# A change to a kernel

A Trainium2 kernel in raw Bass. Each change is traced through the code before it is run; then its result is given, and at the end why.

## The inputs

From the reference program:

~~~python
kernel_name = 'mk_metaformer_d2_conv_nchw128_r2_895375'
~~~

The reference program's inputs, by name, type and shape:

~~~text
x: float32 [8, 64, 112, 112]
L0_conv_wq: float32 [32, 64]
L0_conv_wk: float32 [32, 64]
L0_conv_wv: float32 [32, 64]
L0_conv_wo: float32 [64, 32]
L0_conv_bn_gamma: float32 [64]
L0_conv_bn_beta: float32 [64]
L0_conv_bn_mean: float32 [64]
L0_conv_bn_var: float32 [64]
L0_ffn_router_w: float32 [64, 8]
L0_ffn_router_b: float32 [8]
L0_ffn_expert_w: float32 [8, 64, 64]
L0_ffn_expert_b: float32 [8, 64]
L1_conv_pos: float32 [1, 64, 8, 8]
L1_conv_W_in: float32 [64, 256]
L1_conv_conv_w: float32 [128, 4]
L1_conv_conv_b: float32 [128]
L1_conv_W_xproj: float32 [128, 36]
L1_conv_W_dt: float32 [4, 128]
L1_conv_b_dt: float32 [128]
L1_conv_A_log: float32 [128, 16]
L1_conv_Dp: float32 [128]
L1_conv_W_out: float32 [128, 64]
L1_ffn_gate_w: float32 [32, 64]
L1_ffn_gate_b: float32 [32]
L1_ffn_weight1: float32 [32, 65, 256]
L1_ffn_weight2: float32 [32, 257, 64]
~~~

## The kernel

This version passes the check below. Parts that the changes do not touch are left out, as marked.

~~~python
from contextlib import ExitStack
import concourse.bass as bass
from concourse import mybir
F32 = mybir.dt.float32
BF16 = mybir.dt.bfloat16
U32 = mybir.dt.uint32
ALU = mybir.AluOpType
ACT = mybir.ActivationFunctionType
AX = mybir.AxisListType
P = 128
C = 64
WIN = 7
# ... lines 13 to 15 left out
WS = 8
ST = WS * WS
CONV = 4
NS = 16
RK = 4
DI = 128
# ... lines 22 to 37 left out
def program(nc, x, wq, wk, wv, wo, gamma, beta, mean, var, router_w, router_b, expert_w, expert_b,
            pos, w_in, conv_w, conv_b, w_xproj, w_dt, b_dt, a_log, d_skip, w_out,
            gate_w, gate_b, weight1, weight2, out, x2, x3, logits, tokens):
    B, _, H, W = x.shape
    HW = H * W
    NP = B // 2
    TA = WIN * W
# ... lines 45 to 47 left out
    NWB = W // WS
# ... lines 49 to 55 left out
    with ExitStack() as top:
        def sbuf(name, shape, dt=F32, on=top):
            return on.enter_context(nc.sbuf_tensor(name, shape, dt))
        def psum(name, shape, dt=F32, on=top):
            return on.enter_context(nc.psum_tensor(name, shape, dt))
# ... lines 61 to 79 left out
        shift = sbuf("shift", [P, P])
        w_router = sbuf("w_router", [P, 2 * NE])
        b_router = sbuf("b_router", [P, NE])
        rank8 = sbuf("rank8", [P, NE])
        w_exp = sbuf("w_exp", [P, NE, P])
        b_exp = sbuf("b_exp", [48, P])
        b_exp3 = sbuf("b_exp3", [48, 3, P], BF16)
# ... lines 87 to 93 stand in the diff
        wdt = sbuf("wdt", [RK, DI])
        w_dt_full = sbuf("w_dt_full", [P, DI])
        dt_bias = sbuf("dt_bias", [P, 1])
        decay = sbuf("decay", [P, 4, 4])
# ... lines 98 to 109 left out
        with ExitStack() as st:
# ... lines 111 to 120 left out
            w_in_t = sbuf("w_in_t", [P, 2 * DI], on=st)
            taps = sbuf("taps", [P, DI, CONV], on=st)
# ... lines 123 to 162 left out
            with nc.Block() as block:
                @block.sync
                def _(sp):
                    sp.wait_ge(zeroed, 8)
                    for dst, src in loads:
                        with nc.allow_non_contiguous_dma(reason="small weights, once"):
                            sp.dma_start(dst, src).then_inc(loaded, 16)
                    sp.wait_ge(loaded, 16 * len(loads))
                @block.gpsimd
                def _(pool):
                    g = nc.gpsimd
                    n = [0]
                    def link(ins):
                        n[0] += 1
                        ins.then_inc(masks, 1)
                        pool.wait_ge(masks, n[0])
# ... lines 179 to 204 left out
                def _(pe):
# ... lines 206 to 210 left out
                    nc.tensor.matmul(pd[:, 0:DI], wx4[:], wdt[:], start=True, stop=True).then_inc(prods, 1)
                @block.vector
                def _(dve):
# ... lines 214 to 224 left out
                    def link(ins):
                        n[0] += 1
                        ins.then_inc(dves, 1)
                        dve.wait_ge(dves, n[0])
# ... lines 229 to 233 left out
                    for c0 in (0, C):
                        s = slice(c0, c0 + C)
                        link(v.tensor_scalar(w_qk[s, s], pq[s, 0:C], float(C // 2) ** -0.5, None, ALU.mult))
                        link(v.tensor_tensor(w_vo[s, s], pv[s, 0:C], inv_row[s, :], ALU.mult))
                    link(v.tensor_copy(b_exp3[:, 0, :], b_exp[:]))
                    link(v.tensor_tensor(rest[:], b_exp[:], b_exp3[:, 0, :], ALU.subtract))
                    link(v.tensor_copy(b_exp3[:, 1, :], rest[:]))
                    link(v.tensor_tensor(rest2[:], rest[:], b_exp3[:, 1, :], ALU.subtract))
                    link(v.tensor_copy(b_exp3[:, 2, :], rest2[:]))
                    for i in range(2):
# ... lines 244 to 250 stand in the diff
                        link(v.tensor_copy(w_bc[:, part, :], wx[:, RK:RK + 2 * NS]))
                    link(v.tensor_reduce(fold[:], fold4[:].rearrange("p n j -> p j n"), AX.X, ALU.add))
                    link(v.tensor_scalar(skip[:], ident[:], skip_col[:, 0:1], None, ALU.mult))
        def phase_a():
            HALF = SA // SLOTS
            with ExitStack() as st:
                def sb(name, shape, dt=F32):
                    return [sbuf(f"{name}{i}", shape, dt, st) for i in range(SLOTS)]
                xt = sb("a_x", [P, TA])
                sq = sb("a_sq", [P, TA])
# ... lines 261 to 268 left out
                xn = sb("a_xn", [P, TA])
# ... lines 270 to 281 left out
                def sems(name, turn=1):
                    return new_sems("a_" + name, SLOTS, turn)
                pads_zero = new_sem("a_pads")
                x_loaded, stored = sems("loaded", 16), sems("stored", 16)
                xc_ready, sq_ready, var_ready, ln_ready, rstd_ready = (sems(n) for n in ("xc", "sq", "var", "ln", "rstd"))
                xw_ready = sems("xw", 2)
                t_ready, ts_ready, score_ready, max_ready, sub_ready, exp_ready, sum_ready, rec_ready, prob_ready = (
                    sems(n) for n in ("t", "ts", "score", "max", "sub", "exp", "sum", "rec", "prob"))
                tr_ready, pt_ready, v_ready, vw_ready, o_ready, x1_ready = (
                    sems(n) for n in ("tr", "pt", "v", "vw", "o", "x1"))
                xc2_ready, sq2_ready, var2_ready, ln2_ready, rstd2_ready, xn_ready = (
                    sems(n) for n in ("xc2_", "sq2_", "var2_", "ln2_", "rstd2_", "xn"))
                rout_ready, expl_ready, gtr_ready, gt_ready = (sems(n) for n in ("rout", "expl", "gtr", "gt"))
                small = sems("small", SMALL)
                gate_ready, xg_ready, moe_ready = (sems(n, NE) for n in ("gate", "xg", "moe"))
                acc_ready, res_ready = sems("acc"), sems("res")
                nc.all_engine_barrier()
                def win(t):
                    return t[:].rearrange("p (r w c) -> p r w c", r=WIN, c=WIN)
                def by_win(t):
                    return t[:, :, 0:WT].rearrange("p w (r c) -> p r w c", r=WIN)
                with nc.Block() as block:
                    @block.sync
                    def _(sp):
                        for k in range(NP):
                            with sp.Fori(0, HALF) as j:
                                it = j + (k * HALF + 1)
                                for s in range(SLOTS):
                                    at = (j * SLOTS + s) * TA
                                    sp.wait_ge(x1_ready[s], it)
                                    sp.dma_start(xt[s][:], x_v[k, :, bass.ds(at, TA)]).then_inc(x_loaded[s], 16)
                                for s in range(SLOTS):
                                    at = (j * SLOTS + s) * TA
                                    sp.wait_ge(res_ready[s], it + 1)
                                    sp.dma_start(x2[:, bass.ds(at + k * HW, TA)], res[s][:]).then_inc(stored[s], 16)
                        for s in range(SLOTS):
                            sp.wait_ge(stored[s], 16 * (NP * HALF + 1))
                    @block.gpsimd
                    def _(pool):
                        for s in range(SLOTS):
                            nc.gpsimd.memset(xw[s][:], 0.0).then_inc(pads_zero, 1)
                            nc.gpsimd.memset(pr[s][:], 0.0).then_inc(pads_zero, 1)
                    @block.scalar
                    def _(act):
                        a = nc.scalar.activation
                        nc.scalar.preload_act_table_set("natural_log_exp_and_others")
                        act.wait_ge(pads_zero, 2 * SLOTS)
                        with act.Fori(1, NP * HALF + 1) as it:
                            for s in range(SLOTS):
                                act.wait_ge(xc_ready[s], it + 1)
                                a(sq[s][:], pa[s][:, 0:TA], ACT.Square).then_inc(sq_ready[s], 1)
                            for s in range(SLOTS):
                                act.wait_ge(var_ready[s], it + 1)
                                a(sq[s][:], pb[s][:, 0:TA], ACT.Ln, bias=eps_6[:]).then_inc(ln_ready[s], 1)
                            for s in range(SLOTS):
                                act.wait_ge(ln_ready[s], it + 1)
                                a(sq[s][:], sq[s][:], ACT.Exp, scale=-0.5).then_inc(rstd_ready[s], 1)
# ... lines 339 to 347 left out
                            for s in range(SLOTS):
                                act.wait_ge(xc2_ready[s], it + 1)
                                a(sq[s][:], pa[s][:, 0:TA], ACT.Square).then_inc(sq2_ready[s], 1)
                            for s in range(SLOTS):
                                act.wait_ge(var2_ready[s], it + 1)
                                a(sq[s][:], pb[s][:, 0:TA], ACT.Ln, bias=eps_bn[:]).then_inc(ln2_ready[s], 1)
                            for s in range(SLOTS):
                                act.wait_ge(ln2_ready[s], it + 1)
                                a(sq[s][:], sq[s][:], ACT.Exp, scale=-0.5).then_inc(rstd2_ready[s], 1)
# ... lines 357 to 364 left out
                    def _(dve):
                        v = nc.vector
                        dve.wait_ge(pads_zero, 2 * SLOTS)
                        with dve.Fori(1, NP * HALF + 1) as it:
                            for s in range(SLOTS):
                                dve.wait_ge(rstd_ready[s], it + 1)
                                for side in range(2):
                                    ws = slice(side * (NWA // 2), (side + 1) * (NWA // 2))
                                    v.tensor_tensor(by_win(xw[s][:, side::2, :]), win(pa[s][:, 0:TA])[:, :, ws], win(sq[s])[:, :, ws],
                                                    ALU.mult).then_inc(xw_ready[s], 1)
# ... lines 375 to 453 left out
                            for s in range(SLOTS):
                                chain(s, 12)
                                v.tensor_tensor(o1[s][:], o1[s][:], o2[s][:], ALU.add).then_inc(small[s], 1)
                            for s in range(SLOTS):
                                chain(s, 13)
                                v.tensor_tensor(o1[s][:], o1[s][:], ex[s][:], ALU.mult).then_inc(small[s], 1)
                            for s in range(SLOTS):
                                chain(s, 14)
                                v.tensor_reduce(g1[s][:], o1[s][:], AX.X, ALU.add).then_inc(small[s], 1)
# ... lines 463 to 465 left out
                            for s in range(SLOTS):
                                chain(s, 16)
                                v.tensor_tensor(o1[s][:], o1[s][:], wide(s), ALU.mult).then_inc(small[s], 1)
# ... lines 469 to 480 left out
                            for x in range(NE):
                                for s in range(SLOTS):
# ... lines 483 to 485 left out
                                    v.tensor_tensor(xg[2 * s + x % 2][:], xn[s][:], pb[s][:, 0:TA], ALU.mult).then_inc(xg_ready[s], 1)
                            for s in range(SLOTS):
                                dve.wait_ge(acc_ready[s], it + 1)
                                dve.wait_ge(stored[s], 16 * it)
                                v.tensor_tensor(res[s][:], pa[s][:, 0:TA], x1[s][:], ALU.add).then_inc(res_ready[s], 1)
                    @block.tensor
                    def _(pe):
                        mm = nc.tensor.matmul
                        pe.wait_ge(pads_zero, 2 * SLOTS)
# ... lines 495 to 498 left out
                        with pe.Fori(1, NP * HALF + 1) as it:
# ... lines 500 to 503 left out
                            for s in range(SLOTS):
                                pe.wait_ge(sq_ready[s], it + 1)
                                strip(pb[s], average[:], sq[s]).then_inc(var_ready[s], 1)
# ... lines 507 to 512 left out
                            for s in range(SLOTS):
                                pe.wait_ge(pads_zero, 2 * SLOTS)
# ... lines 515 to 533 left out
                            for s in range(SLOTS):
                                pe.wait_ge(pads_zero, 2 * SLOTS)
# ... lines 536 to 547 left out
                            for s in range(SLOTS):
                                pe.wait_ge(sq2_ready[s], it + 1)
                                strip(pb[s], average[:], sq[s]).then_inc(var2_ready[s], 1)
                            for s in range(SLOTS):
                                pe.wait_ge(xn_ready[s], it + 1)
# ... lines 553 to 578 left out
                            for s in range(SLOTS):
                                for n in range(3):
                                    for a, b in banks(TA):
                                        last = mm(pa[s][:, a:b], b_exp3[:, n, :], gt[s][:, a:b], start=False, stop=(n == 2))
                                last.then_inc(acc_ready[s], 1)
        def phase_b():
# ... lines 585 to 601 stand in the diff
                if core == -1:
                    c = ahead.index(name)
                elif core == 0 and kind == FIRST:
                    c = len(ahead) + first_turn.index((0, name))
                elif kind == LAST:
                    c = len(ahead) - len(final) + TURN * (N - 1) + last_turn.index((core, name))
# ... lines 608 to 611 left out
            with ExitStack() as st:
                def sb(name, shape, dt=F32):
                    return sbuf("b_" + name, shape, dt, st)
                def ring(name, n):
                    return [sb(f"{name}{i}", [P, TB]) for i in range(n)]
                def sem(name, turn=1):
                    return new_sem("b_" + name, turn)
                def sems(name, n=2, turn=1):
                    return [sem(f"{name}{i}", turn) for i in range(n)]
                xt = sb("x", [P, TB])
# ... lines 622 to 628 stand in the diff
                xl = sb("xl", [P, TB])
                lg = sb("lg", [2 * EC, TB])
                tok = sb("tok", [P, TB])
                gate = ring("gate", 2)
# ... lines 633 to 645 left out
                hh = ring("h", RA)
                hc = ring("hc", RC)
                ww = [psum(f"b_w{i}", [P, 2 * BANK], F32, st) for i in range(NW)]
                yy = psum("b_y", [P, 2 * BANK], F32, st)
# ... lines 650 to 658 stand in the diff
                    sems(n) for n in ("high", "mid", "parts", "skip", "yz"))
                a_ready, h_ready = (sems(n, RA, TILES // RA) for n in ("a", "h"))
                b_ready = sems("b", RB, TILES // RB)
                hc_ready = sems("hc", RC, TILES // RC)
                gate1_ready = sem("gate1")
                folded = sem("fold", 8)
                sq2_ready, rstd2_ready, xl_ready = (sem(n) for n in ("sq2", "rstd2", "xl"))
                nc.all_engine_barrier()
                def win(t):
                    return t[:, 0:TB].rearrange("p (r w c) -> p r w c", r=WS, c=WS)
# ... lines 669 to 696 left out
                with nc.Block() as block:
                    @block.sync
                    def _(sp):
                        def turn(it, kind):
                            p = it - 1
                            if kind != LAST:
                                sp.wait_ge(sq_ready, it + 1)
# ... lines 704 to 714 stand in the diff
                            for i in range(2):
# ... lines 716 to 726 stand in the diff
                    @block.gpsimd
                    def _(pool):
                        def tile(t, i, it, kind):
                            s = UNIT * i + t
# ... lines 731 to 734 left out
                            nc.gpsimd.tensor_tensor(hc[s % RC][:], hh[s % RA][:], ct[t // 4 % 2][:], ALU.mult).then_inc(hc_ready[s % RC], 1)
                        def products(i, o):
                            pool.wait_ge(dt_ready[i], o + 1)
                            nc.gpsimd.tensor_tensor(dtu[i][:], dt[i][:], u[i][:], ALU.mult).then_inc(dtu_ready[i], 1)
                            pool.wait_ge(dtu_ready[i], o + 1)
                            first = dt[i][:].rearrange("p (w t) -> p w t", t=ST)[:, :, 0]
                            nc.gpsimd.tensor_tensor(first, first, resets[:], ALU.add).then_inc(reset_ready[i], 1)
                        def turn(it, kind):
# ... lines 743 to 753 stand in the diff
                        with pool.Fori(2, N) as it:
                            turn(it, MIDDLE)
                        turn(N, LAST)
                    @block.scalar
                    def _(act):
                        a = nc.scalar.activation
                        def move(core, name, it, kind, dst, func=ACT.Copy, rows=P, cols=slice(0, TB), **more):
                            w = wait_made(act, core, name, it, kind)
                            a(dst, w[0:rows, cols], func, **more).then_inc(read(core, name, it, kind), 1)
                        def move_spread(core, b, name, it, kind, i, cur):
                            if cur is not None:
                                s = UNIT * i + 12 + b
                                act.wait_ge(a_ready[s % RA], used(cur, s, RA) + 1)
                            move(core, f"{name}dt{b}", it, kind, dts[b][:])
                            if cur is not None:
                                act.wait_ge(b_ready[s % RB], used(cur, s, RB) + 1)
                            move(core, f"{name}du{b}", it, kind, dus[b][:])
                        def move_block(core, name, m, it, kind, i, cur):
                            if cur is not None:
                                s = UNIT * i + 4 * (m - 2) + 3
                                if name[-2:] in ("nB", "B1", "B2", "B3"):
                                    act.wait_ge(b_ready[s % RB], used(cur, s, RB) + 1)
                                else:
# ... lines 777 to 783 stand in the diff
                            a(xc[:], w[:, 0:TB], ACT.Copy).then_inc(read(core, "xc", it, kind), 1)
                        def norm_ends(core, it, kind, names):
                            steps = {"var": (sq, eps_6, rstd_ready), "var2": (sq2, eps_bn, rstd2_ready)}
                            for name in names:
                                move(core, name, it, kind, steps[name][0][:], ACT.Ln, bias=steps[name][1][:])
                            for name in names:
                                wait_moved(act, core, name, it, kind)
                                a(steps[name][0][:], steps[name][0][:], ACT.Exp, scale=-0.5).then_inc(steps[name][2], 1)
# ... lines 792 to 808 left out
                        def softplus_end(o):
                            for i in range(2):
                                act.wait_ge(e_ready[i], o + 1)
                                a(dtu[i][:], dtu[i][:], ACT.Ln, bias=one_col[:]).then_inc(l_ready[i], 1)
# ... lines 813 to 816 left out
                        def final_norm_start(core, it, kind):
                            w = wait_made(act, core, "xc2", it, kind)
                            a(sq2[:], w[:, 0:TB], ACT.Square).then_inc(sq2_ready, 1)
                            a(xl[:], w[:, 0:TB], ACT.Copy).then_inc(read(core, "xc2", it, kind), 1)
# ... lines 821 to 826 left out
                        def core(i, it, kind):
                            prepares = i == 1 and kind != LAST
                            norms = i == 0 and kind != LAST
                            finals = i == 0 and kind != FIRST
                            here = (i, it, kind)
                            for t in range(UNIT):
# ... lines 833 to 837 left out
                                if t == 0:
                                    move_spread(i, 3, "", it, kind, i - 1, it)
                                if t == 1:
                                    move_block(i, "B1", 1, it, kind, i, it)
                                if t == 2:
# ... lines 843 to 849 stand in the diff
                                    norm_start(*here, it + 1)
                                if t == 8 and finals:
# ... lines 852 to 876 stand in the diff
                        norm_start(*here, 1)
                        norm_ends(*here, ["var"])
                        silus(*here, 1)
                        softplus_start(*here, 1)
# ... lines 881 to 888 stand in the diff
                            core(i, 1, FIRST)
                        with act.Fori(2, N) as it:
                            for i in range(2):
                                core(i, it, MIDDLE)
                        for i in range(2):
                            core(i, N, LAST)
                        final_norm_start(2, N, LAST)
# ... lines 896 to 898 left out
                    def _(dve):
                        v = nc.vector
                        def inputs(t, i, it, kind):
# ... lines 902 to 905 left out
                            v.tensor_tensor(bb[s % RB][:], dus[t % 4][:], bt[t // 4 % 2][:], ALU.mult).then_inc(b_ready[s % RB], 1)
                        def scan(s, it):
# ... lines 908 to 910 left out
                            v.tensor_tensor_scan(hh[s % RA][:], aa[s % RA][:], bb[s % RB][:], 0.0,
                                                 ALU.mult, ALU.add).then_inc(h_ready[s % RA], 1)
                        def norm(core, it, kind, o, seq_free):
                            dve.wait_ge(rstd_ready, o + 1)
                            wait_moved(dve, core, "xc", it, kind)
                            v.tensor_tensor(xc[:], xc[:], sq[:], ALU.mult).then_inc(xn_ready, 1)
# ... lines 917 to 925 stand in the diff
                            v.tensor_tensor(dt[i][:], dt[i][:], dtu[i][:], ALU.add).then_inc(dt_ready[i], 1)
                        def low_parts(i, o, cur):
                            h = slice(C, P)
# ... lines 929 to 937 left out
                        def gated(i, o, rows):
# ... lines 939 to 941 left out
                            v.tensor_tensor(yz[i][:], yy[:, 0:TB], gate[i][:], ALU.mult).then_inc(yz_ready[i], 1)
# ... lines 943 to 946 left out
                        def residual(core, it, kind, o):
# ... lines 948 to 950 left out
                            v.tensor_tensor(win(x3s), seqs(w), win(xr), ALU.add).then_inc(read(core, "out", it, kind), 1)
                        def final_norm(core, it, kind, o):
                            dve.wait_ge(rstd2_ready, o + 1)
                            wait_moved(dve, core, "xc2", it, kind)
                            v.tensor_tensor(xl[:], xl[:], sq2[:], ALU.mult).then_inc(xl_ready, 1)
                        def core(i, it, kind):
                            finals = kind != FIRST and i == 0
                            here = (i, it, kind)
                            for t in range(UNIT):
                                s = UNIT * i + t
# ... lines 961 to 980 stand in the diff
                            low_parts(i, 1, (-1, 0, FIRST))
                        for i in range(2):
                            core(i, 1, FIRST)
                        with dve.Fori(2, N) as it:
# ... lines 985 to 993 left out
                    def _(pe):
                        mm = nc.tensor.matmul
# ... lines 996 to 998 left out
                            return ww[w]
                        def strip(core, name, it, kind, weight, src, rows=slice(0, P)):
                            w = product(core, name, it, kind)
# ... lines 1002 to 1012 stand in the diff
                            pe.wait_ge(x_loaded, 16 * o + 16)
                            strip(core, "xc", it, kind, center[:], xt)
                        def norm_end(core, it, kind, o):
# ... lines 1016 to 1026 stand in the diff
                                strip(core, f"pre{i}", it, kind, w_dt_full[:], u[i])
                        def xps(core, it, kind):
                            for i in range(2):
                                strip(core, f"xp{i}", it, kind, w_bc[:].rearrange("p a n -> p (a n)"), u[i])
                        def spread_block(core, b, name, it, kind, i, o):
                            if o is not None:
                                pe.wait_ge(reset_ready[i], o + 1)
                            strip(core, f"{name}dt{b}", it, kind, spread[:, b, :], dt[i])
                            strip(core, f"{name}du{b}", it, kind, spread[:, b, :], dtu[i])
                        def state_block(core, name, m, it, kind, i, o=None):
                            if o is not None:
                                pe.wait_ge(parts_ready[i], o + 1)
                            strip(core, name, it, kind, rows_bc[:, m, :], parts[i])
                        def skip_start(i, it):
                            pe.wait_ge(yz_ready[1 - i], it + i)
                            for lo, hi in banks(TB):
                                last = mm(yy[:, lo:hi], skip[:], u[i][:, lo:hi], start=True, stop=False)
                            last.then_inc(skip_ready[i], 1)
# ... lines 1045 to 1054 left out
                        def out(core, it, kind, o):
                            for i in range(2):
                                pe.wait_ge(yz_ready[i], o + 1)
                            w = product(core, "out", it, kind)
                            for lo, hi in banks(TB):
                                for i in range(2):
                                    last = mm(w[C * i:C * i + C, lo:hi], w_out_t[:], yz[i][:, lo:hi], start=True, stop=True)
                            last.then_inc(made[place(core, "out", it, kind)[0]], 1)
# ... lines 1063 to 1076 left out
                        def core(i, it, kind):
                            prepares = i == 1 and kind != LAST
                            norms = i == 0 and kind != LAST
                            finals = i == 0 and kind != FIRST
                            n, o, here = 1 - i, it + i, (i, it, kind)
                            for t in range(UNIT):
# ... lines 1083 to 1086 left out
                                if t == 2:
                                    state_block(i, "C1", 5, it, kind, i)
                                    if prepares:
                                        conv(*here, 0, o)
                                if t == 3:
                                    if not (kind == FIRST and i == 0):
                                        fold_row(1 - i, it - (1 - i), 3)
# ... lines 1094 to 1105 stand in the diff
                                    fold_row(i, it, 0)
                                    if finals:
                                        final_norm_start(*here, it - 1)
                                if t == 8:
                                    if norms:
                                        norm_end(*here, it + 1)
                                    if finals:
# ... lines 1113 to 1117 left out
                                if t == 10:
                                    state_block(i, "C3", 7, it, kind, i)
                                    if prepares:
                                        xps(*here)
                                if t == 11:
                                    fold_row(i, it, 1)
                                    if finals:
# ... lines 1125 to 1135 stand in the diff
                        here = (-1, 0, FIRST)
                        norm_start(*here, 1)
                        norm_end(*here, 1)
                        conv(*here, 0, 1)
                        conv(*here, 1, 1)
                        gates(*here)
# ... lines 1142 to 1149 stand in the diff
                            core(i, 1, FIRST)
                        with pe.Fori(2, N) as it:
                            for i in range(2):
                                core(i, it, MIDDLE)
                        for i in range(2):
                            core(i, N, LAST)
                        fold_row(1, N, 3)
# ... lines 1157 to 1160 left out
        def phase_c():
# ... lines 1162 to 1165 left out
            with ExitStack() as st:
                def sb(name, shape, dt=F32):
                    return sbuf("c_" + name, shape, dt, st)
                def sem(name, turn=0):
                    return new_sem("c_" + name, turn)
# ... lines 1171 to 1197 left out
                w_loaded, l_loaded, zeroed, top_ready, neg_ready, exp_ready, e8_ready, taken = (
                    sem(n) for n in ("wl", "ll", "zero", "top", "neg", "exp", "e8", "taken"))
                chain, idx_ready, gathered, pooled, tr_ready, px_ready, h_ready, gelu_ready = (
                    sem(n) for n in ("chain", "idx", "gath", "pooled", "tr", "px", "h", "gelu"))
                o_ready, ot_ready, or_ready, mix_ready, g_ready = (sem(n) for n in ("o", "ot", "or", "mix", "gr"))
                x_loaded, stored = ([sem(f"{n}{i}", 16) for i in range(2)] for n in ("xl", "st"))
                y_prod, y_ready = ([sem(f"{n}{i}", 1) for i in range(2)] for n in ("yp", "yr"))
                nc.all_engine_barrier()
                DV = 6 + TOPK
                for tile in range(B // IMG):
# ... lines 1208 to 1213 left out
                    with nc.Block() as block:
                        @block.sync
                        def _(sp):
                            for kk in range(IMG // 2):
                                at = (b0 // 2 + kk) * HW
                                sp.dma_start(lt[2 * EC * kk:2 * EC * (kk + 1), :], logits[:, at:at + HW]).then_inc(l_loaded, 16)
                            if tile == 0:
                                sp.dma_start(w1[:], weight1.rearrange("e d h -> d e h")).then_inc(w_loaded, 16)
# ... lines 1222 to 1225 left out
                                sp.dma_start(w2b[:], weight2[:, HID:HID + 1, :].rearrange("e a o -> a e o")).then_inc(w_loaded, 16)
                            for kk, n in turns:
                                k = b0 // 2 + kk
                                with sp.Fori(0, n) as j:
                                    for s in range(2):
                                        at = (j * 2 + s) * CK
                                        done = j + (tile * per + kk * half + 1)
                                        sp.wait_ge(y_ready[s], done)
                                        sp.dma_start(xs[s][:], x3[:, bass.ds(at + k * HW, CK)]).then_inc(x_loaded[s], 16)
                                    for s in range(2):
                                        at = (j * 2 + s) * CK
                                        done = j + (tile * per + kk * half + 1)
                                        sp.wait_ge(y_ready[s], done + 1)
                                        sp.dma_start(out_v[k, :, bass.ds(at, CK)], ys[s][:]).then_inc(stored[s], 16)
                            for s in range(2):
                                sp.wait_ge(stored[s], 16 * (per * (tile + 1) + 1))
# ... lines 1242 to 1256 left out
                        def _(dve):
# ... lines 1258 to 1268 left out
                            v.tensor_scalar(neg[:], top[:, 0:1], -1.0, None, ALU.mult).then_inc(neg_ready, 1)
                            n = [tile * DV]
                            def link(ins):
                                n[0] += 1
                                ins.then_inc(chain, 1)
                                dve.wait_ge(chain, n[0])
# ... lines 1275 to 1306 left out
                        def _(pe):
                            mm = nc.tensor.matmul
# ... lines 1309 to 1365 left out
~~~

## The check

Each version is built for the chip and then run in the instruction-level simulator with its race detector on. The run must end, and the outputs must be finite and agree with the reference within bounds. A version can fail by a data race, a semaphore race, a deadlock, NaN or inf, wrong values, a read of memory that it has not written, or a refusal by the build. The simulator fills memory that was never written with NaN and refuses most reads of bytes that still belong to an earlier tile. The race detector takes semaphore waits and drains, with what follows from them, as order. Queue order serves between TensorE's matmuls and transposes, except in the row-tile case below; on another engine it does not order a compute instruction's write after an earlier compute instruction's read, whatever the distance. It also counts as data races, when nothing orders them, two engines on one PSUM bank and 32-partition quadrant, reads included; two matmuls from different row tiles of one tiling mode into one bank and quadrant; and two Pool instructions in which different Q7 cores both read or both write the same 16 partitions, the cores being counted from each operand's start partition. A wait on an engine's compute instruction covers its earlier compute instructions. Most reads of SBUF or PSUM bytes last written under another tensor's name are refused, padding included.

## Change 1, to the kernel above

~~~diff
--- before.py
+++ after.py
@@ -87,7 +87,7 @@
         pick = sbuf("pick", [48, NE, P], BF16)
         pos_t = sbuf("pos_t", [P, ST])
         w_z = sbuf("w_z", [P, 2, DI])
-        w_conv = sbuf("w_conv", [P, 2, CONV, DI])
+        w_conv = sbuf("w_conv", [P, 2, CONV // 2, DI])
         conv_bias = sbuf("conv_bias", [P, 1])
         wx = sbuf("wx", [P, RK + 2 * NS])
         wx4 = sbuf("wx4", [RK, P])
@@ -244,7 +244,8 @@
                         q = slice(C * i, C * i + C)
                         link(v.tensor_copy(w_z[q, i, :], w_in_t[q, DI:2 * DI]))
                         for k in range(CONV):
-                            link(v.tensor_tensor(w_conv[q, i, k, :], w_in_t[q, 0:DI], taps[q, :, k], ALU.mult))
+                            q = slice(C * ((i + k // 2) % 2), C * ((i + k // 2) % 2) + C)
+                            link(v.tensor_tensor(w_conv[q, i, k % 2, :], w_in_t[q, 0:DI], taps[q, :, k], ALU.mult))
                     link(v.tensor_copy(w_dt_full[:], pd[:, 0:DI]))
                     link(v.tensor_scalar(decay[:], decay[:], -1.0, -1e-12, ALU.mult, ALU.min))
                     for part in range(4):
@@ -585,17 +586,18 @@
             N = NP * SB
             final = ("out", "xc2", "var2", "lgp", "tok0", "tok1")
             ahead = ("xc", "var", "conv0", "conv1", "z0", "z1", "pre0", "pre1", "xp0", "xp1",
-                     "ndt0", "ndu0", "ndt1", "ndu1", "nB", "ndt2", "ndu2", "nC")
-            core0 = ("dt3", "du3", "B1", "C1", "out", "B2", "C2", "xc", "xc2", "var", "var2", "B3", "C3",
-                     "lgp", "tok0", "tok1", "ndt0", "ndu0", "ndt1", "ndu1", "nB", "ndt2", "ndu2", "nC")
+                     "ndt0", "ndu0", "nB", "ndt1", "ndu1", "ndt2", "ndu2", "nC")
+            core0 = ("dt3", "du3", "B1", "C1", "B2", "C2", "out", "xc", "xc2", "var", "var2", "B3", "C3",
+                     "lgp", "tok0", "tok1", "ndt0", "ndu0", "nB", "ndt1", "ndu1", "ndt2", "ndu2", "nC")
             core1 = ("dt3", "du3", "B1", "C1", "conv0", "conv1", "z0", "z1", "B2", "C2", "pre0", "pre1", "B3", "C3",
-                     "xp0", "xp1", "ndt0", "ndu0", "ndt1", "ndu1", "nB", "ndt2", "ndu2", "nC")
+                     "xp0", "xp1", "ndt0", "ndu0", "nB", "ndt1", "ndu1", "ndt2", "ndu2", "nC")
             whole = [(0, n) for n in core0] + [(1, n) for n in core1]
             first_turn = [(0, n) for n in core0 if n not in final]
             last_turn = ([(0, n) for n in core0 if n not in ("xc", "var")] +
                          [(1, n) for n in core1 if n not in ahead] + [(2, n) for n in final])
             TURN = len(whole)
             NW = 3
+            SL = NWB * (CONV - 1 + ST)
             assert TURN % NW == 0 and N >= 3
             MIDDLE, FIRST, LAST = "middle", "first", "last"
             def place(core, name, it, kind):
@@ -622,7 +624,7 @@
                 xr = sb("xr", [P, TB])
                 sq = sb("sq", [P, TB])
                 xc = sb("xc", [P, TB])
-                seq = sb("seq", [P, NWB, CONV - 1 + ST])
+                seq = [sb(f"seq{i}", [P, NWB, CONV - 1 + ST]) for i in range(2)]
                 resets = sb("resets", [P, NWB])
                 x3s = sb("x3s", [P, TB])
                 sq2 = sb("sq2", [P, TB])
@@ -650,9 +652,11 @@
                 pads_zero = sem("pads", 0)
                 x_loaded, xr_loaded, x3_stored, lg_stored = (sem(n, 16) for n in ("loaded", "xrl", "x3st", "lgst"))
                 tok_stored = sem("tokst", 32)
+                shifted = sem("shifted", 32)
                 made = sems("made", NW)
                 moved = sems("moved", NW)
-                sq_ready, rstd_ready, xn_ready, seq_ready = (sem(n) for n in ("sq", "rstd", "xn", "seq"))
+                sq_ready, rstd_ready, xn_ready = (sem(n) for n in ("sq", "rstd", "xn"))
+                seq_ready = sems("seq")
                 abs_ready, e_ready, l_ready, dt_ready, dtu_ready, reset_ready = (
                     sems(n) for n in ("abs", "e", "l", "dt", "dtu", "reset"))
                 high_ready, mid_ready, parts_ready, skip_ready, yz_ready = (
@@ -704,11 +708,24 @@
                                 sp.dma_start(xt[:], x2[:, bass.ds((p + 1) * TB, TB)]).then_inc(x_loaded, 16)
                             if kind != FIRST:
                                 store(0, it, kind)
+                            if kind != LAST:
+                                shift_seq(it + 1)
+                            if kind != FIRST:
+                                store_rest(0, it, kind)
                             sp.dma_start(xr[:], x2[:, bass.ds(p * TB, TB)]).then_inc(xr_loaded, 16)
+                        def shift_seq(o):
+                            sp.wait_ge(seq_ready[0], o + 1)
+                            sp.wait_ge(seq_ready[1], o + 1)
+                            for i in range(2):
+                                flat = seq[i][:].rearrange("p w t -> p (w t)")
+                                sp.dma_start(flat[C * (1 - i):C * (1 - i) + C, 0:SL - 2],
+                                             flat[C * i:C * i + C, 2:SL]).then_inc(shifted, 16)
                         def store(core, it, kind):
                             p = it - 2
                             wait_moved(sp, core, "out", it - (core == 2), kind)
                             sp.dma_start(x3[:, bass.ds(p * TB, TB)], x3s[:]).then_inc(x3_stored, 16)
+                        def store_rest(core, it, kind):
+                            p = it - 2
                             wait_moved(sp, core, "lgp", it - (core == 2), kind)
                             sp.dma_start(logits[:, bass.ds(p * TB, TB)], lg[:]).then_inc(lg_stored, 16)
                             wait_moved(sp, core, "tok1", it - (core == 2), kind)
@@ -716,11 +733,13 @@
                                 sp.dma_start(tokens_v[i, :, bass.ds(p * NCH, NCH), :],
                                              tok[:].rearrange("p (n i c) -> p n i c", i=2, c=C)[:, :, i, :]).then_inc(tok_stored, 16)
                         sp.dma_start(xt[:], x2[:, 0:TB]).then_inc(x_loaded, 16)
+                        shift_seq(1)
                         turn(1, FIRST)
                         with sp.Fori(2, N) as it:
                             turn(it, MIDDLE)
                         turn(N, LAST)
                         store(2, N + 1, LAST)
+                        store_rest(2, N + 1, LAST)
                         sp.wait_ge(x3_stored, 16 * (N + 1))
                         sp.wait_ge(lg_stored, 16 * (N + 1))
                         sp.wait_ge(tok_stored, 32 * (N + 1))
@@ -743,11 +762,12 @@
                             for i in range(2):
                                 for t in range(UNIT):
                                     tile(t, i, it, kind)
-                                    if i and kind != LAST and t in (11, 13):
-                                        products((t - 11) // 2, it + 1)
-                        nc.gpsimd.memset(seq[:], 0.0).then_inc(pads_zero, 1)
+                                    if i and kind != LAST and t in (10, 12):
+                                        products((t - 10) // 2, it + 1)
+                        for i in range(2):
+                            nc.gpsimd.memset(seq[i][:], 0.0).then_inc(pads_zero, 1)
                         nc.gpsimd.memset(resets[:], RESET).then_inc(pads_zero, 1)
-                        pool.wait_ge(pads_zero, 2)
+                        pool.wait_ge(pads_zero, 3)
                         for i in range(2):
                             products(i, 1)
                         turn(1, FIRST)
@@ -777,7 +797,7 @@
                                     act.wait_ge(hc_ready[s % RC], used(cur, s, RC) + 1)
                             move(core, name, it, kind, (bt if "B" in name else ct)[m % 2][:])
                         def norm_start(core, it, kind, o):
-                            act.wait_ge(seq_ready, o)
+                            act.wait_ge(seq_ready[1], o)
                             act.wait_ge(parts_ready[1], o)
                             w = wait_made(act, core, "xc", it, kind)
                             a(sq[:], w[:, 0:TB], ACT.Square).then_inc(sq_ready, 1)
@@ -843,7 +863,7 @@
                                     move_block(i, "C1", 1, it, kind, i, it)
                                 if t == 7 and prepares:
                                     silus(*here, it + 1)
-                                if t == 6 + i:
+                                if t == 5 + 2 * i:
                                     move_block(i, "B2", 2, it, kind, i, it)
                                     move_block(i, "C2", 2, it, kind, i, it)
                                 if t == 7 and norms:
@@ -852,25 +872,25 @@
                                     final_norm_start(*here)
                                 if t == 9 and i == 0:
                                     norm_ends(*here, ["var"] * norms + ["var2"] * finals)
-                                if t == 9 and prepares:
+                                if t == 8 and prepares:
                                     softplus_start(*here, it + 1)
                                 if t == 9:
+                                    if prepares:
+                                        softplus_end(it + 1)
                                     move_block(i, "B3", 3, it, kind, i, it)
                                 if t == 10:
                                     move_block(i, "C3", 3, it, kind, i, it)
                                     if prepares:
-                                        softplus_end(it + 1)
                                         high_parts(*here)
                                 if t == 12 and finals:
                                     final_moves(*here, it - 1)
                                 if kind == LAST and i:
                                     continue
-                                if t == 13:
+                                if t == 14:
                                     move_spread(i, 0, "n", it, kind, i, it)
-                                if t == 14:
-                                    move_spread(i, 1, "n", it, kind, i, it)
                                     move_block(i, "nB", 4, it, kind, i, it)
                                 if t == 15:
+                                    move_spread(i, 1, "n", it, kind, i, it)
                                     move_spread(i, 2, "n", it, kind, i, it)
                                     move_block(i, "nC", 4, it, kind, i, it)
                         here = (-1, 0, FIRST)
@@ -881,8 +901,8 @@
                         softplus_end(1)
                         high_parts(*here)
                         move_spread(-1, 0, "n", 0, FIRST, 0, None)
+                        move_block(-1, "nB", 0, 0, FIRST, 0, None)
                         move_spread(-1, 1, "n", 0, FIRST, 0, None)
-                        move_block(-1, "nB", 0, 0, FIRST, 0, None)
                         move_spread(-1, 2, "n", 0, FIRST, 0, None)
                         move_block(-1, "nC", 0, 0, FIRST, 0, None)
                         for i in range(2):
@@ -917,9 +937,11 @@
                             dve.wait_ge(xn_ready, o + 1)
                             if seq_free:
                                 wait_moved(dve, before(0, it, kind)[0], "z1", *before(0, it, kind)[1:])
-                            v.tensor_tensor(seq[:, :, CONV - 1:].rearrange("p w (r c) -> p r w c", c=WS), win(xc),
-                                            pos_t[:].rearrange("p (r c) -> p r c", c=WS).unsqueeze(2).broadcast_to([P, WS, NWB, WS]),
-                                            ALU.add).then_inc(seq_ready, 1)
+                            for i in range(2):
+                                q = slice(C * i, C * i + C)
+                                v.tensor_tensor(seq[i][q, :, CONV - 1:].rearrange("p w (r c) -> p r w c", c=WS), win(xc)[q],
+                                                pos_t[q].rearrange("p (r c) -> p r c", c=WS).unsqueeze(2).broadcast_to([C, WS, NWB, WS]),
+                                                ALU.add).then_inc(seq_ready[i], 1)
                         def steps(i, o, cur):
                             dve.wait_ge(l_ready[i], o + 1)
                             wait_moved(dve, cur[0], f"pre{i}", *cur[1:])
@@ -961,20 +983,21 @@
                                 inputs(t, *here)
                                 if not (kind == FIRST and s == 0):
                                     scan(s - 1, it)
-                                if t == 4 and not (kind == FIRST and i == 0):
+                                if t == 3 and not (kind == FIRST and i == 0):
                                     gated(1 - i, it - 1 + i, 8 * it + 4 * i)
                                 if t == 5 and i == 0:
                                     gate_over(it, kind)
-                                if t == 6 and finals:
+                                if t == 5 and finals:
                                     residual(*here, it - 1)
                                 if t == 10 and i == 0 and kind != LAST:
                                     norm(*here, it + 1, True)
                                 if t == 11 and finals:
                                     final_norm(*here, it - 1)
+                                if t in (10, 11) and i and kind != LAST:
+                                    steps(t - 10, it + 1, here)
                                 if t in (11, 12) and i and kind != LAST:
-                                    steps(t - 11, it + 1, here)
                                     low_parts(t - 11, it + 1, here)
-                        dve.wait_ge(pads_zero, 2)
+                        dve.wait_ge(pads_zero, 3)
                         norm(-1, 0, FIRST, 1, False)
                         for i in range(2):
                             steps(i, 1, (-1, 0, FIRST))
@@ -1002,11 +1025,11 @@
                             for lo, hi in banks(TB):
                                 last = mm(w[rows, lo:hi], weight, src[:, lo:hi], start=True, stop=True)
                             last.then_inc(made[place(core, name, it, kind)[0]], 1)
-                        def windows(core, name, it, kind, weights, shifts):
+                        def windows(core, name, it, kind, src, weights, shifts):
                             w = product(core, name, it, kind)
                             for lo, hi in banks(TB):
                                 for n, (weight, shift) in enumerate(zip(weights, shifts)):
-                                    last = mm(w[:, lo:hi], weight, seq[:, lo // ST:hi // ST, shift:shift + ST],
+                                    last = mm(w[:, lo:hi], weight, src[:, lo // ST:hi // ST, shift:shift + ST],
                                               start=(n == 0), stop=(n == len(weights) - 1))
                             last.then_inc(made[place(core, name, it, kind)[0]], 1)
                         def norm_start(core, it, kind, o):
@@ -1016,11 +1039,11 @@
                             pe.wait_ge(sq_ready, o + 1)
                             strip(core, "var", it, kind, average[:], sq)
                         def conv(core, it, kind, i, o):
-                            pe.wait_ge(seq_ready, o + 1)
-                            windows(core, f"conv{i}", it, kind, [w_conv[:, i, k, :] for k in range(CONV)], range(CONV))
+                            pe.wait_ge(shifted, 32 * o + 32)
+                            windows(core, f"conv{i}", it, kind, seq[i], [w_conv[:, i, k, :] for k in range(CONV // 2)], range(CONV // 2))
                         def gates(core, it, kind):
                             for i in range(2):
-                                windows(core, f"z{i}", it, kind, [w_z[:, i, :]], [CONV - 1])
+                                windows(core, f"z{i}", it, kind, seq[i], [w_z[:, i, :]], [CONV - 1])
                         def pres(core, it, kind):
                             for i in range(2):
                                 wait_moved(pe, core, f"conv{i}", it, kind)
@@ -1094,12 +1117,13 @@
                                     if prepares:
                                         conv(*here, 1, o)
                                         gates(*here)
-                                if t == 5 and finals:
-                                    out(*here, it - 1)
+                                if t == 5:
+                                    state_block(i, "B2", 2, it, kind, i)
+                                    state_block(i, "C2", 6, it, kind, i)
+                                    if finals:
+                                        out(*here, it - 1)
                                 if t == 6:
                                     skip_start(i, it)
-                                    state_block(i, "B2", 2, it, kind, i)
-                                    state_block(i, "C2", 6, it, kind, i)
                                     if norms:
                                         norm_start(*here, it + 1)
                                 if t == 7:
@@ -1125,11 +1149,10 @@
                                         final_products(*here, it - 1)
                                 if t == 13 and not (kind == LAST and i):
                                     spread_block(i, 0, "n", it, kind, n, o)
-                                if t == 14 and not (kind == LAST and i):
-                                    spread_block(i, 1, "n", it, kind, n, None)
                                     state_block(i, "nB", 0, it, kind, n, o)
                                 if t == 15:
                                     if not (kind == LAST and i):
+                                        spread_block(i, 1, "n", it, kind, n, None)
                                         spread_block(i, 2, "n", it, kind, n, None)
                                         state_block(i, "nC", 4, it, kind, n)
                                     fold_row(i, it, 2)
@@ -1142,8 +1165,8 @@
                         pres(*here)
                         xps(*here)
                         spread_block(-1, 0, "n", 0, FIRST, 0, 1)
+                        state_block(-1, "nB", 0, 0, FIRST, 0, 1)
                         spread_block(-1, 1, "n", 0, FIRST, 0, None)
-                        state_block(-1, "nB", 0, 0, FIRST, 0, 1)
                         spread_block(-1, 2, "n", 0, FIRST, 0, None)
                         state_block(-1, "nC", 4, 0, FIRST, 0)
                         for i in range(2):
~~~

### Trace

1. The hunks, in order.
   - `w_conv` halves its tap axis, and the setup loop fills both 64-row halves through a redefined `q`.
   - The product lists `ahead`, `core0` and `core1` are reordered (`nB` before `ndt1`, `B2 C2` before `out`), and `SL` is added.
   - `seq` becomes two buffers, `shifted` (32 a turn) is added and `seq_ready` becomes a pair.
   - SP gains `shift_seq`, and `store` is split into `store` and `store_rest`.
   - Pool moves `products` to t = 10, 12 and does three memsets (`pads_zero` 3).
   - ACT waits on `seq_ready[1]` and moves `B2/C2`, `softplus_*`, `nB` and spread 1 to other values of t.
   - DVE writes `seq[i]` per half, `gated` goes to t = 3, `residual` to t = 5, and `steps` to 10, 11.
   - PE's `windows` takes a source, `conv` waits on `shifted`, `B2/C2` go to t = 5 ahead of `out` and `skip_start`, and `nB` goes to t = 13.

2. Weights. For i = 0, k = 0, 1 give q = rows 0..63 and k = 2, 3 give rows 64..127; for i = 1 the halves swap. The old loop already read `w_in_t` and `taps` on both halves, so both are loaded. Each i still makes four `link` calls, and `w_z` is written before `q` is redefined. All 128 rows of every `w_conv[:, i, k]` slab are written.

3. Shift data. `flat[..., 0:SL - 2]` takes `flat[..., 2:SL]` from the other half. Conv reads offsets 0..64 per window; in the last window offset 64 is flat index SL-67+64 = SL-3, the last one copied. The z window reads 3..66. The two uncopied elements hold the memset zero, and w_z is meant to be nonzero only on rows q, as before. The values are finite and the taps line up.

4. Does the shift race or miscount? `shifted` starts at 32, by analogy with `x_loaded` (turn 16, first wait 32). Two DMAs of 16 bring it to 64 at o = 1, which is `32 * o + 32`. The Trainium skill's page on DMA says only the full increment means landed, and PE waits for both in full. The overwrite of `seq` follows the wait on `z1` moved, which follows PE's conv and gates, which follow `shifted`. This is ordered both ways.

5. SP order. Turn it waits for `seq_ready` ≥ it+2, which `norm(*here, it + 1, True)` gives at DVE core 0, t = 10. `store_rest` and the `xr` load come after; `xr` is next read in turn it+1. No cycle shows here. `norm_start` on ACT waits on `seq_ready[1]`, the last of DVE's reads of `xc`, so that hand-over holds.

6. DVE operands. `seq[i][q]`, `win(xc)[q]` and `pos_t[q]` all start at partition 0 or 64 together. Legal, same quadrant.

7. Product order against the lists. Core 0 on PE: B2, C2, out at t = 5, xc at 6, xc2 at 7, var, var2 at 8. Both cores: ndt0, ndu0, nB at 13, then ndt1, ndu1, ndt2, ndu2, nC at 15. The lists agree. `ahead` keeps 18 names and each core 24, so `TURN` stays 48, a multiple of 3.

8. Slot reuse in core 0. The order is dt3 du3 B1 C1 B2 C2 out over three slots. B2 reuses du3's slot, C2 B1's, out C1's; ACT moves those at t = 0, 1, 2. `out` also needs `yz_ready` of both sequences, the last from `gated(1)` at DVE t = 3, which needs `fold_row(..., 3)` at PE t = 3. ACT's C2 move at t = 5 needs Pool's tile 3, hence `scan(3)` at DVE t = 4, after `gated`. No wait runs backwards.

9. Slot reuse in core 1. The order is dt3 du3 B1 C1 conv0 conv1 z0 z1 B2 C2, positions 0 to 9. z1 (7) reuses conv0's slot (4), B2 (8) conv1's (5), C2 (9) z0's (6). PE issues conv0 at t = 2, conv1, z0, z1 at t = 3, then B2 and C2 at t = 5, and only at t = 6 `skip_start(i, it)`. So B2 cannot be written until conv1 has been moved, and that now stands ahead of `skip_start(1, it)`.

10. What does moving conv1 need? `pres` runs `wait_moved(pe, core, f"conv{i}", it, kind)` and then feeds `u[i]` to `pre{i}`, so the move of conv1 is the step that writes `u[1]` for turn it+1. Yet `skip_start(1, it)` reads `u[1]` of the present turn: `mm(yy[:, lo:hi], skip[:], u[i][:, lo:hi], ...)`, and increments `skip_ready[1]`. The write must follow that read. The body of `silus` is left out, but a passing version must order it, and `skip_ready` is the semaphore that signals it.

11. Was the old order free of this? Old PE: conv0, conv1, z0, z1, then at t = 6 `skip_start`, then B2. Only z1 stood ahead of `skip_start`, and it needs conv0 moved into `u[0]`, whose skip ran in core 0. So `skip_start(1)` could run, ACT could then move conv1, and B2 followed.

12. New order, turn 1, core 1, `prepares` true. PE makes conv0, conv1, z0; ACT reaches `silus` at t = 7 and moves conv0; PE makes z1 and then stops at B2, waiting for conv1 moved. ACT stops before conv1's move, waiting for `skip_start(1, 1)`. PE has that instruction behind B2 on its in-order queue. Could DVE or Pool release it? `skip_start`'s own wait, `yz_ready[0]` ≥ 2, is met by `gated(0)` at DVE t = 3, but PE never gets there. ACT's own B2 move also stands after `silus` at t = 7. The cycle closes in the first turn on every schedule.

13. Rest. Pool's `products(0)` after tile 10 needs `steps(0)` at DVE t = 10, before `scan(10)` at t = 11; `products(1)` after tile 12 needs `steps(1)` at t = 11. `softplus_end` at ACT t = 9 precedes them. These close.

14. Weighing. The shifted-copy scheme holds in values and order. The move of `B2/C2` ahead of `skip_start` makes a cycle among PE's slot wait, ACT's write of `u[1]` and PE's own later read. It is certain wherever that write is guarded; unguarded it would have been a race already before. The forecast is a deadlock in the first turn of core 1.

Verdict before the run: it deadlocks (chance of passing: 5 in 100).

### Result

The version deadlocked.

~~~text
DeadlockException: Deadlock detected!
simulate(): machine quiescent with 22 timeline(s) still parked — deadlock:
  Core 0: ACT waits for PE, PE waits for ACT.
  The program has branches, so an instruction said to be still to come may never run.
  Core 0: ACT is stuck at I-1939 (EventSemaphore, just before kernel.py:782): b_skip1 (Sem137) is 1 and must be >= 2. PE I-3588 (Matmult, kernel.py:1066) would add 1, but comes 5 instructions after I-3581, where PE is stuck; 2 more instructions would add to it.
  Core 0: PE is stuck at I-3581 (Matmult, kernel.py:1026): b_moved2 (Sem112) is 14 and must be >= 15. ACT I-1940 (Activation, kernel.py:782) would add 1, but comes 1 instruction after I-1939, where ACT is stuck; 34 more instructio
~~~

## Trying a fix

Step 12 found this cycle: ACT waits for `b_skip1` to reach 2 before moving conv1, while PE's B2 strip waits for `b_moved2` to reach 15. `skip_start(1, it)` must precede B2 on PE; core 0 can keep the new order.

~~~diff
--- before.py
+++ after.py
@@ -1119,4 +1119,6 @@
                                         gates(*here)
                                 if t == 5:
+                                    if i:
+                                        skip_start(i, it)
                                     state_block(i, "B2", 2, it, kind, i)
                                     state_block(i, "C2", 6, it, kind, i)
@@ -1124,5 +1126,6 @@
                                         out(*here, it - 1)
                                 if t == 6:
-                                    skip_start(i, it)
+                                    if i == 0:
+                                        skip_start(i, it)
                                     if norms:
                                         norm_start(*here, it + 1)
~~~

Core 1 regains the order z1, skip, B2, C2, so ACT can move conv1. The skip itself waits for `gated(0)` at DVE t = 3, which needs only the fold issued earlier at PE t = 3. Product lists and counts stay unchanged. The remaining risk is a fault in later turns that the early stop hid: the shifted copy, the earlier `products`, or a left-out slot wait. Chance of passing: 80 in 100.

The patched version passed the check.

The run confirms that `skip_start(1, it)` ahead of B2 opens the cycle, and the check found no second fault behind it; the patched version was not run on a chip. The patch cures the fault. In core 1 B2 and C2 again follow the skip, though all three calls now stand at `t == 5`. By the printed lines the call might also stand after `gates(*here)` at t = 3, outside `if prepares:`. The forecast's "needs only the fold" is too narrow: `gated` also reads `gate[i]`, and its waits are left out.

## Why change 1 failed

The deciding rule, from the message and the code, is that PE takes its instructions in order, so an instruction that waits for a slot also holds back everything behind it. Before the change `skip_start` stood ahead of B2, so the slot wait could not hold it back. A chip would be harmed too (not run): the semaphore waits are part of the program, and the Trainium skill's page on TensorE keeps matmuls in program order.

The trace in hindsight. The forecast before the first run was right. Steps 9 to 12 decided it.

Step 1 is false in one item: it says ACT moves "`nB` and spread 1 to other values of t". ACT's in-loop `nB` stays at t == 14; spread 0 goes from 13 to 14 and spread 1 from 14 to 15. Nothing rests on it. The four `link` calls for each i in step 2 are those of the tap loop; with the one that writes `w_z` there are five, as before.

Step 10 rested on the left-out body of `silus`; the message settles that doubt, since ACT is parked on `b_skip1`. Step 4 inferred the start value of `shifted` "by analogy"; `new_sem` is left out, and the patched version's pass supports it.

To carry over. When products sharing a ring of slots are issued earlier on an in-order engine, find each slot's previous user and what its move waits for, and check that no instruction satisfying that wait now stands later on the same queue.
